# A change to a kernel

A Trainium2 kernel in Tile. Each change is traced through the code before it is run; then its result is given, and at the end why.

## The inputs

From the reference program:

~~~python
kernel_name = 'mk_flamingo_gated_d2_seqx_r4_8e3410'
~~~

The reference program's inputs, by name, type and shape:

~~~text
x: float32 [16, 100, 256]
ctx_1024: float32 [16, 361, 256]
g_xattn: float32 [2]
g_ffn: float32 [2]
L0_xattn_wq: float32 [256, 256]
L0_xattn_bq: float32 [256]
L0_xattn_wk: float32 [256, 256]
L0_xattn_bk: float32 [256]
L0_xattn_wv: float32 [256, 256]
L0_xattn_bv: float32 [256]
L0_xattn_wo: float32 [256, 256]
L0_xattn_bo: float32 [256]
L0_xattn_w1: float32 [256, 1024]
L0_xattn_b1: float32 [1024]
L0_xattn_w2: float32 [1024, 256]
L0_xattn_b2: float32 [256]
L0_xattn_g1: float32 [256]
L0_xattn_be1: float32 [256]
L0_xattn_g2: float32 [256]
L0_xattn_be2: float32 [256]
L0_ffn_gate_w: float32 [256, 8]
L0_ffn_gate_b: float32 [8]
L0_ffn_w1: float32 [8, 256, 512]
L0_ffn_b1: float32 [8, 512]
L0_ffn_w2: float32 [8, 256, 512]
L0_ffn_b2: float32 [8, 512]
L0_ffn_wg: float32 [8, 512, 512]
L0_ffn_bg: float32 [8, 512]
L0_ffn_w3: float32 [8, 512, 256]
L0_ffn_b3: float32 [8, 256]
L1_xattn_Wq_w: float32 [256, 256]
L1_xattn_Wq_b: float32 [256]
L1_xattn_Wk_w: float32 [256, 256]
L1_xattn_Wk_b: float32 [256]
L1_xattn_Wv_w: float32 [256, 256]
L1_xattn_Wv_b: float32 [256]
L1_xattn_Wo_w: float32 [256, 256]
L1_xattn_Wo_b: float32 [256]
L1_ffn_norm_scale: float32 [256]
L1_ffn_wg: float32 [256, 16]
L1_ffn_bg: float32 [16]
L1_ffn_w1: float32 [16, 256, 512]
L1_ffn_b1: float32 [16, 512]
L1_ffn_w2: float32 [16, 256, 256]
L1_ffn_b2: float32 [16, 256]
~~~

## The kernel

This version passes the check below. Parts that the changes do not touch are left out, as marked.

~~~python
from contextlib import ExitStack
import concourse.bass as bass
import concourse.tile as tile
from concourse import mybir
from concourse._compat import with_exitstack
F32 = mybir.dt.float32
I32 = mybir.dt.int32
SP = mybir.EngineType.SP
PE, DVE = mybir.EngineType.PE, mybir.EngineType.DVE
AF = mybir.ActivationFunctionType
ALU = mybir.AluOpType
AX = mybir.AxisListType
PSUM = bass.MemoryType.PSUM
P = 128
B, T, S, D = 16, 100, 361, 256
H, HD = 16, 16
GB = 2
GT = GB * T
PRE = [range(b, b + GB) for b in range(0, B, GB)]
POST = PRE[:-1] + [range(b, b + 1) for b in PRE[-1]]
QT = 4 * T
DFF0, DFF = 1024, 512
E0, K0 = 8, 2
E1, K1, I1 = 16, 4, 256
EPS = 1e-5
LIMIT, ALPHA = 7.0, 1.702
FAR = 3.0e38
NTOK = B * T
BLK = 256
REGION = -(-NTOK // BLK) * BLK
def more_of(ne, k):
    return (NTOK * k - ne) // BLK
def likely_of(ne, k):
    return -(-(2 * NTOK * k - ne * BLK) // (2 * BLK))
NM0, NM1 = more_of(E0, K0), more_of(E1, K1)
NL0, NL1 = likely_of(E0, K0), likely_of(E1, K1)
KCH = [(0, 128), (128, 128), (256, S - 256)]
ROWS = ["bv0", "bo0", "b2", "g1", "be1", "g2", "be2", "bv1", "bo1", "ns"]
COLS = {}
# ... lines 40 to 44 left out
NCOLS = _at
NSMALL = 4 + E0 + E1
# ... lines 47 to 77 left out
):
    nc = tc.nc
    cp = ctx.enter_context(tc.tile_pool(name="const", bufs=1))
    wp = ctx.enter_context(tc.tile_pool(name="weights", bufs=2))
    xtp = ctx.enter_context(tc.tile_pool(name="xt", bufs=3))
    actp = ctx.enter_context(tc.tile_pool(name="act", bufs=6))
    tok = ctx.enter_context(tc.tile_pool(name="tok", bufs=8))
    sm = ctx.enter_context(tc.tile_pool(name="small", bufs=3))
    ps1 = ctx.enter_context(tc.tile_pool(name="ps1", bufs=4, space=PSUM))
    def big_ps(name):
        return ps2.tile([P, 2, 512], F32, tag="big", name=name)
    def one_ps(name):
        return ps1.tile([P, 512], F32, tag="one", name=name)
    def one_big(name):
        return ps2.tile([P, 2, BLK], F32, tag="big", name=name)
    def act(name):
        return actp.tile([P, 4, QT], F32, tag="act", name=name)
    def half(name):
        return actp.tile([P, 4, GT], F32, tag="half", bufs=4, name=name)
# ... lines 97 to 100 left out
    def attention_turn(n):
        nonlocal kvp, ps2
        turn.close()
        ps2 = turn.enter_context(
            tc.tile_pool(name=f"ps2a{n}", bufs=2 - n, space=PSUM, reuse_waits="tile")
        )
        kvp = turn.enter_context(tc.tile_pool(name=f"kv{n}", bufs=2, reuse_waits="tile"))
        vpads.clear()
        maxes.clear()
        for m in range(2 + n):
            v = kvp.tile([P, 3, H, 32], F32, tag=f"v{m}", bufs=1, name=f"v{n}_{m}")
            if n == 0:
                t = kvp.tile([T, 4, 32], F32, tag=f"mx{m}", bufs=1, name=f"mx{m}")
# ... lines 114 to 118 left out
    def experts_turn(n):
        nonlocal blk, ps2, midp
        turn.close()
        if n == 0:
            midp = mid.enter_context(tc.tile_pool(name="mid", bufs=1))
        else:
            mid.close()
        ps2 = turn.enter_context(tc.tile_pool(name=f"ps2e{n}", bufs=2, space=PSUM, reuse_waits="tile"))
        blk = turn.enter_context(tc.tile_pool(name=f"block{n}", bufs=3, reuse_waits="tile"))
    xall = cp.tile([T, B, D], F32, tag="x", name="x")
    xs = [xall[:, b, :] for b in range(B)]
    nc.sync.dma_start(xall[:, 0:GB, :], x[0:GB].rearrange("b t d -> t b d"))
    col = cp.tile([P, NCOLS], F32, tag="col", name="col")
    nc.gpsimd.dma_start(col, cols)
    con = cp.tile([P, 2 * P + E0 * E0 + E1 * E1], F32, tag="con", name="con")
# ... lines 134 to 136 left out
    before = {
        E0: con[:, 2 * P : 2 * P + E0 * E0],
        E1: con[:, 2 * P + E0 * E0 : 2 * P + E0 * E0 + E1 * E1],
    }
    small = cp.tile([P, NSMALL], F32, tag="smallrow", name="smallrow")
    nc.gpsimd.dma_start(small, smalls.partition_broadcast(P))
    rowt = {}
    def spread_rows(first, last, queue):
        t = cp.tile([P, last - first, D], F32, tag=f"row{first}", name=f"row{first}")
        queue.dma_start(t, rows[first:last].partition_broadcast(P))
        for k in range(first, last):
            rowt[ROWS[k]] = t[:, k - first, :]
    spread_rows(0, 2, nc.gpsimd)
    spread_rows(6, 7, nc.gpsimd)
    eps = cp.tile([P, 1], F32, tag="eps", name="eps")
    nc.vector.memset(eps, EPS)
    mhalf = cp.tile([P, 1], F32, tag="mhalf", name="mhalf")
    nc.vector.memset(mhalf, -0.5)
    eps2 = cp.tile([P, 1], F32, tag="eps2", name="eps2")
    nc.vector.memset(eps2, EPS * EPS)
    def rw(name, n=T):
        return rowt[name][:n]
    def cl(name, k):
        s, n = COLS[name]
        assert k < n
        return col[:, s + k : s + k + 1]
    def loaded(pool, tag, w, shape, **how):
        t = pool.tile([P, *shape], F32, tag=tag, name=f"{tag}_0", **how)
        nc.sync.dma_start(t, w.rearrange("(c p) f -> p c f", p=P))
        return t
    def context(b, name):
        cx = (midp or kvp).tile([P, 2, S], F32, tag="ctx", bufs=2, name=f"ctx_{name}")
        dma = nc.sync.dma_start(cx, ctxT[b].rearrange("(c p) s -> p c s", p=P))
        return cx, dma
    def biases_16(t, name, queue):
        for c in range(2):
            for u in range(2):
                k = COLS[name][0] + 2 * c + u
                at_rows = cols[:, k : k + 1].rearrange("(i r) o -> i r o", r=32)[:, 0:HD]
                queue.dma_start(t[64 * u : 64 * u + 64, c : c + 1], at_rows)
    def packed(w, to):
        return to.rearrange("p c (h d) -> p c h d", d=HD), w.rearrange("p c (h r) -> p c h r", r=32)[:, :, :, 0:HD]
# ... lines 179 to 182 left out
    bias_16 = cp.tile([P, 2, 2], F32, tag="bias0", name="bias0_16")
# ... lines 184 to 188 left out
    wk_16 = wp.tile([P, 2, D], F32, tag="w3", name="wk0_16")
    nc.vector.tensor_copy(*packed(wk, wk_16))
    k_16 = [wp.tile([P, 2, S], F32, tag=t, name=f"k_16_{t}") for t in ("w1", "w2")]
    rest = wp.tile([P, 1024], F32, tag="w2", name="wq0_16")
# ... lines 193 to 195 left out
    q_16 = wp.tile([P, 2, 512], F32, tag="w1", name="q_16")
    q_16 = [q_16[:, m, 0 : 2 * GT].rearrange("p (c q) -> p c q", c=2) for m in range(2)]
    kts = [kvp.tile([P, 4, S], F32, tag=f"kt{m}", bufs=1, name=f"kt0_{m}") for m in range(2)]
    qzs = [half(f"q_0_{m}") for m in range(2)]
    hs = [half(f"h_0_{m}") for m in range(2)]
    wo = wp.tile([P, 2, D], F32, tag="wo", name="wo0", bufs=1)
    w1 = wp.tile([P, 2, DFF0], F32, tag="wg", name="fw1")
    w2 = wp.tile([P, DFF0 // P, D], F32, tag="wg", name="fw2")
    def load_others():
        nc.sync.dma_start(xall[:, GB : 2 * GB, :], x[GB : 2 * GB].rearrange("b t d -> t b d"))
        spread_rows(2, 6, nc.sync)
        wo_rows = wo0.rearrange("(c h r) f -> h r c f", c=2, h=8)
        for h in range(8):
            nc.sync.dma_start(wo[HD * h : HD * (h + 1)], wo_rows[h, 0:HD])
    def load_later():
        nc.sync.dma_start(w1, fw1.rearrange("(c p) f -> p c f", p=P))
        nc.sync.dma_start(w2, fw2.rearrange("(c p) f -> p c f", p=P))
        nc.sync.dma_start(xall[:, 2 * GB :, :], x[2 * GB :].rearrange("b t d -> t b d"))
        spread_rows(7, 9, nc.sync)
    g0 = cp.tile([P, 2, E0], F32, tag="gate0", name="gate0")
    nc.gpsimd.dma_start(g0, gate0.rearrange("(c p) e -> p c e", p=P))
    g1 = cp.tile([P, 2, E1], F32, tag="gate1", name="gate1")
    nc.gpsimd.dma_start(g1, gate1.rearrange("(c p) e -> p c e", p=P))
    nscol = cp.tile([P, 2], F32, tag="nscol", name="nscol")
# ... lines 220 to 222 left out
    b3 = cp.tile([E0, D], F32, tag="b3", name="b3")
    nc.gpsimd.dma_start(b3, mb3)
    b2e = cp.tile([E1, D], F32, tag="b2e", name="b2e")
    nc.gpsimd.dma_start(b2e, eb2)
    tg = cp.tile([P, 4], F32, tag="tg", name="tg")
    nc.scalar.activation(tg, small[:, 0:4], AF.Tanh)
    def gated_row(name):
        nc.vector.tensor_scalar(rw(name), rw(name), tg[:T, 0:1], None, ALU.mult)
    def counted(name, shape, pattern, base=0, channel=0):
        n = cp.tile(shape, I32, tag="counted", name=f"{name}_i")
        nc.gpsimd.iota(n, pattern=pattern, base=base, channel_multiplier=channel)
        f = cp.tile(shape, F32, tag=name, name=name)
        nc.gpsimd.tensor_copy(f, n)
        return f
    tokid = counted("tokid", [P, B], [[T, B]], channel=1)
    padid = counted("padid", [P, BLK // P], [[P, BLK // P]], base=NTOK, channel=1)
    steps = counted("steps", [P, REGION // BLK], [[BLK, REGION // BLK]])
    ordinal = counted("ordinal", [P, max(NM1, E1)], [[1, max(NM1, E1)]])
    earlier = counted("earlier", [T, T], [[1, T]], channel=-1)
    nc.gpsimd.tensor_scalar(earlier, earlier, 0.0, None, ALU.is_gt)
    ones = cp.tile([T, P], F32, tag="ones", name="ones")
    nc.gpsimd.memset(ones, 1.0)
    padrow = cp.tile([P, BLK // P, D + 1 + E1], F32, tag="padrow", name="padrow")
    nc.gpsimd.memset(padrow, 0.0)
    nc.gpsimd.tensor_copy(padrow[:, :, D], padid)
    class Experts:
        def __init__(self, layer, ne, k, nm, naccs, scale=None):
            self.layer, self.ne, self.k, self.nm, self.scale = layer, ne, k, nm, scale
            self.width = D + 1 + ne
            self.rows = tc.dram_tile([ne * REGION + BLK, self.width], F32, name=f"rows{layer}")
            self.accs = [tc.dram_tile([NTOK + BLK, D], F32, name=f"acc{layer}_{n}") for n in range(naccs)]
            self.firsts = counted(f"firsts{layer}", [P, ne], [[REGION, ne]], base=1)
            self.masks = cp.tile([T, B, ne], F32, tag=f"masks{layer}", name=f"masks{layer}")
            self.scatters, self.seen = [], None
        def cleared(self, e):
            h = BLK // P
            pad = padrow[:, :, : self.width]
            n = REGION // BLK if e < self.ne else 1
            at = self.rows[e * REGION : e * REGION + n * BLK, :]
            at = at.rearrange("(r h p) c -> p h r c", p=P, h=h)
            return [
                nc.sync.dma_start(at[:, m], pad[:, m, None, :].to_broadcast([P, n, self.width])) for m in range(h)
            ]
        def zeroed(self):
            return [
                nc.sync.dma_start(
                    acc[0:NTOK, :].rearrange("(r p) d -> p r d", p=64),
                    padrow[:64, 0, None, :D].to_broadcast([64, NTOK // 64, D]),
                )
                for acc in self.accs[1:]
            ]
        def based(self, b):
            nc.sync.dma_start(self.accs[0][b * T : (b + 1) * T, :], xs[b])
        def sums(self, n, bs):
            return self.accs[n][bs.start * T : bs.stop * T, :].rearrange("(b t) d -> t b d", t=T)
        def noted(self, bs, rest, name):
            if self.seen is None:
                self.seen = sm.tile([T, GB, self.ne], F32, tag=f"seen{self.layer}", name=f"seen{self.layer}")
                nc.vector.memset(self.seen[:, 0, :], 0.0)
            t = self.seen
            self.seen = sm.tile([T, GB, self.ne], F32, tag=f"seen{self.layer}", name=f"seen_{name}")
            n = len(bs)
            for j in range(n):
                to = t[:, j + 1, :] if j + 1 < n else self.seen[:, 0, :]
                nc.vector.scalar_tensor_tensor(to, rest[:, j, :], -FAR, t[:, j, :], ALU.is_equal, ALU.add)
            return t
        def placed(self, bs, seen, name):
            ne, k, n = self.ne, self.k, len(bs)
            pp = one_ps(f"place_{name}")
            flat = "p j e -> p (j e)"
# ... lines 293 to 305 left out
            toi = sm.tile([T, GB, k], I32, tag="toi", name=f"toi_{name}")
# ... lines 307 to 322 left out
        def planned(self):
            ne, nm, layer = self.ne, self.nm, self.layer
            pc = one_ps(f"count{layer}")
            sums = sm.tile([T, ne], F32, tag="sums", bufs=1, name=f"sums{layer}")
            nc.vector.tensor_reduce(sums, self.masks.rearrange("p b e -> p e b"), AX.X, ALU.add)
            nc.tensor.matmul(pc[:, :ne], ones, sums, start=True, stop=True)
            cnt = blk.tile([P, ne], F32, tag="cnt", bufs=1, name=f"cnt{layer}")
            nc.vector.tensor_copy(cnt, pc[:, :ne])
            def work(name, *dims):
                n = 1
                for d in dims:
                    n *= d
                t = act(name).rearrange("p a q -> p (a q)")[:, :n]
                if len(dims) == 1:
                    return t
                return t.rearrange("p (a b) -> p a b", a=dims[0])
            ns = REGION // BLK - 1
            w = work(f"w0_{layer}", ne, ns)
            nc.vector.tensor_tensor(
                w,
                cnt[:, :, None].to_broadcast([P, ne, ns]),
                steps[:, None, 1:].to_broadcast([P, ne, ns]),
                ALU.is_gt,
            )
            nblk = blk.tile([P, ne], F32, tag="nblk", bufs=1, name=f"nblk{layer}")
# ... lines 348 to 355 left out
            lo = blk.tile([P, ne], F32, tag="lo", bufs=1, name=f"lo{layer}")
            nc.vector.tensor_reduce(lo, w, AX.X, ALU.add)
            hi = blk.tile([P, ne], F32, tag="hi", bufs=1, name=f"hi{layer}")
            nc.vector.tensor_tensor(hi, lo, nblk, ALU.add)
            self.of = of = blk.tile([P, nm, ne], F32, tag=f"of{layer}", bufs=1, name=f"of{layer}")
# ... lines 361 to 366 left out
            tab = blk.tile([P, 2 * nm + 1], F32, tag=f"tab{layer}", bufs=1, name=f"tab{layer}")
# ... lines 368 to 374 left out
            some = blk.tile([P, nm], F32, tag="some", bufs=1, name=f"some{layer}")
# ... lines 376 to 380 left out
            self.tab = cp.tile([1, 2 * nm + 1], I32, tag=f"tabi{layer}", name=f"tabi{layer}")
            nc.vector.tensor_copy(self.tab, tab[0:1])
        def value(self, at, most, engines):
            return nc.values_load(
                self.tab[0:1, at : at + 1], engines=engines, min_val=0, max_val=most,
                skip_runtime_bounds_check_because="computed from counts: an expert, a row, a count of blocks",
            )
        def fetched(self, i):
# ... lines 389 to 394 left out
            xg = blk.tile([P, 2, self.width], F32, tag="xg", bufs=4, name=f"xg{self.layer}_{i}")
# ... lines 396 to 398 left out
            for sent in self.scatters:
                tc.add_manual_dep(
# ... lines 401 to 405 left out
        def opened(self, i, xg):
# ... lines 407 to 409 left out
            else:
                w = blk.tile([P, 2, ne], F32, tag="wsel", name=f"wsel_{name}")
                of = self.of[:, i - ne, None, :].to_broadcast([P, 2, ne])
                nc.vector.tensor_tensor(w, xg[:, :, D + 1 :], of, ALU.mult)
                gt = blk.tile([P, 2], F32, tag="gt", name=f"bgt_{name}")
                nc.vector.tensor_reduce(gt, w, AX.X, ALU.add)
            ids = blk.tile([P, 2], I32, tag="ids", bufs=6, name=f"ids_{name}")
# ... lines 417 to 422 left out
            xt = blk.tile([P, 2, BLK], F32, tag="bxt", name=f"bxt_{name}")
# ... lines 424 to 431 left out
        def biases(self, i, names, nf):
            ne, ns = self.ne, len(names)
            at = COLS[names[0]][0]
            every = col[:, at : at + ns * ne * nf].rearrange("p (s e f) -> p s e f", s=ns, e=ne)
            if i < ne:
                return lambda s, f: every[:, s, i, f : f + 1]
            w = blk.tile([P, ns, nf, ne], F32, tag="bsel", name=f"bsel{self.layer}_{i}")
            of = self.of[:, i - ne, None, None, :].to_broadcast([P, ns, nf, ne])
            nc.vector.tensor_tensor(w, every.rearrange("p s e f -> p s f e"), of, ALU.mult)
            t = blk.tile([P, ns, nf], F32, tag="bias", name=f"bias{self.layer}_{i}")
            nc.vector.tensor_reduce(t, w, AX.X, ALU.add)
            return lambda s, f: t[:, s, f : f + 1]
        def closed(self, i, py, gt, ids):
            name = f"{self.layer}_{i}"
            y = blk.tile([P, 2, D], F32, tag="by", bufs=6, name=f"by_{name}")
# ... lines 447 to 450 left out
            for h in range(2):
                added = nc.gpsimd.indirect_dma_start(
                    out=self.accs[i % len(self.accs)][:, :],
                    out_offset=bass.IndirectOffsetOnAxis(ap=ids[:, h : h + 1], axis=0),
                    in_=y[:, h, :],
# ... lines 456 to 461 left out
    def normed(tiles, outs, name):
        n = len(tiles)
        st = sm.tile([T, n, 6], F32, tag="st", name=f"st_{name}")
        mv = sm.tile([T, n, 2], F32, tag="mv", name=f"mv_{name}")
# ... lines 466 to 468 left out
        rs = sm.tile([T, n], F32, tag="rs", name=f"rs_{name}")
# ... lines 470 to 474 left out
    def transposed(t, xt, j, name):
        pt = one_ps(f"tr_{name}")
        ptv = pt[:, 0 : 2 * T].rearrange("p (c q) -> p c q", c=2)
        for c in range(2):
            nc.tensor.transpose(ptv[:, c, :], t[:, c * P : (c + 1) * P], ident[:T, :T])
        nc.scalar.copy(xt[:, :, j * T : (j + 1) * T], ptv)
    def padded(to, t):
        for j in range(8):
            i, u = j % 4, j // 4
            last = nc.sync.dma_start(to[32 * i : 32 * i + HD, u::2], t[HD * j : HD * j + HD])
        return last
    def all_of(steps):
        while True:
            try:
                next(steps)
            except StopIteration as end:
                return end.value
    STOP = object()
    def weave_all(main, fills, loose, ratio):
# ... lines 494 to 506 left out
        rest = []
        for steps in parked + queue:
            if any(steps is f for f in fills):
                for _ in steps:
                    pass
            else:
                rest.append(steps)
        return rest
    def weave(main, fills, loose, ratio, due=0.0):
        queue, parked = [*loose, *fills], []
        for t in chain((0.0,), main):
            queue, parked = parked + queue, []
            due += 1.8 if t is None else ratio * t
            while due > 0 and queue:
                t = next(queue[0], STOP)
                if t is STOP:
                    queue.pop(0)
                elif t is None:
                    parked.append(queue.pop(0))
                else:
                    due -= t
        queue = parked + queue
        while any(steps is f for f in fills for steps in queue):
            queue = [steps for steps in queue if next(steps, STOP) is not STOP]
        return queue
    def keys0(b):
        kc, cx = k_16[b % 2], at[b]["cx"]
        at[b]["kt"] = kts[b % 2]
        for c in range(2):
            ps = one_ps(f"kps_0_{b}_{c}")
            for hc in range(2):
                nc.tensor.matmul(
                    ps[:, :S], wk_16[:, hc, c * P : (c + 1) * P], cx[:, hc, :], start=(hc == 0), stop=(hc == 1)
                )
            nc.scalar.activation(kc[:, c, :], ps[:, :S], AF.Identity, bias=bias_16[:, 0, c : c + 1])
            yield 1.4
    def placed0(b):
        return padded(kts[b % 2], k_16[b % 2])
    def values0(b):
        me, cx = at[b], at[b].pop("cx")
        me["vp"] = vp = vpads[b % len(vpads)]
        for kc, (k0, kn) in enumerate(KCH):
            ps = one_ps(f"vps_0_{b}_{kc}")
# ... lines 550 to 589 left out
    def routed(ex, g, xt, gw, bias0, gate):
        ne, k, name = ex.ne, ex.k, f"{ex.layer}_{g}"
        bs = POST[g]
        n = len(bs)
        pl = one_ps(f"lg_{name}")
        def part(i):
            return pl[:T, i * n * ne : (i + 1) * n * ne].rearrange("p (j e) -> p j e", j=n)
# ... lines 597 to 607 left out
        best = sm.tile([T, GB, 8], F32, tag="best", name=f"best_{name}")[:, :n]
# ... lines 609 to 619 left out
        top = sm.tile([T, GB], F32, tag="top", name=f"top_{name}")[:, :n]
# ... lines 621 to 623 left out
        gates = sm.tile([T, GB, ne], F32, tag="gates", name=f"gates_{name}")[:, :n]
# ... lines 625 to 628 left out
    def add_biases(gates, bias, ne, g, name):
        pt = one_ps(f"gt_{name}")
        bs = POST[g]
        n = len(bs)
        for j in range(n):
            nc.tensor.transpose(pt[:ne, j * T : (j + 1) * T], gates[:, j, :], ident[:T, :T])
        gt = sm.tile([E1, GT], F32, tag="gt", name=f"gt_{name}", bufs=2)
# ... lines 636 to 671 left out
        more = ex.value(2 * ex.nm, ex.nm, mybir.ALL_ENGINES)
        with tc.If(more > likely):
            run(range(ex.ne + likely, ex.ne + ex.nm))
    qts, xns = {}, {}
    starts, hiddens = {}, {}
    def prepare0(g):
        bs = PRE[g]
        ts = [tok.tile([T, D], F32, tag="xn", bufs=8, name=f"xn0_{b}") for b in bs]
        yield from normed([xs[b] for b in bs], ts, f"a0_{g}")
        xns.update(zip(bs, ts))
    def start0(g):
        while PRE[g][0] not in xns:
            yield None
        xt = xtp.tile([P, 2, GT], F32, tag="xt", name=f"xt0_{g}")
        for j, b in enumerate(PRE[g]):
            transposed(xns[b], xt, j, f"a0_{b}")
            nc.gpsimd.tensor_tensor(xns[b], xns[b], rw("bo0"), ALU.add)
            nc.gpsimd.tensor_tensor(xs[b], xs[b], rw("be2"), ALU.add)
            yield 0.4
        ps, to = one_ps(f"qps_0_{g}"), q_16[g % 2]
        for c in range(2):
            for hc in range(2):
                nc.tensor.matmul(
                    ps[:, c * GT : (c + 1) * GT], wq_16[:, hc, c * P : (c + 1) * P], xt[:, hc, :],
                    start=(hc == 0), stop=(hc == 1),
                )
            nc.scalar.activation(to[:, c, :], ps[:, c * GT : (c + 1) * GT], AF.Identity, bias=bias_16[:, 1, c : c + 1])
            yield 0.8
        padded(qzs[g % 2], to)
    def query(b):
        return qzs[b // GB % 2][:, :, b % GB * T : (b % GB + 1) * T]
    def maxima0(b):
        name, me = f"0_{b}", at[b]
        kt, q, mx = me["kt"], query(b), maxes[b % 2]
        for c in range(4):
            ps = [big_ps(f"mx_{name}_{c}_{pr}") for pr in range(2)]
            for i in range(4):
                r = 32 * i
                nc.tensor.matmul(
                    ps[i // 2][:T, i % 2, :S], q[r : r + 32, c, :], kt[r : r + 32, c, :], start=True, stop=True
                )
            for pr in range(2):
                nc.vector.tensor_reduce(
                    mx[:, 2 * pr : 2 * pr + 2, HD + c], ps[pr][:T, :, :S], AX.X, ALU.max
                )
            yield 1.0
    def lowered0(b):
        name, me = f"0_{b}", at[b]
        pm = one_ps(f"mt_{name}")
        nc.tensor.transpose(pm[:, :T], maxes[b % 2].rearrange("p i r -> p (i r)"), ident[:T, :T])
        me["qf"] = qf = kvp.tile([P, 4, T], F32, tag="qf", name=f"qf_{name}")
        nc.vector.tensor_tensor(qf, query(b), pm[:, None, :T].to_broadcast([P, 4, T]), ALU.subtract)
        yield 0.2
    def scores0(b):
        name, me = f"0_{b}", at[b]
        me["es"] = es = []
        for kc, (_, kn) in enumerate(KCH):
            e = act(f"e_{name}_{kc}")
            ps = scores(me["kt"], me["qf"], kc, name)
            for pr in range(2):
                nc.scalar.activation(
                    e[:kn, 2 * pr : 2 * pr + 2, :], ps[pr][:kn, :, :QT], AF.Exp, scale=HD**-0.5
                )
            yield 1.0
            es.append(e)
    def weighted0(b):
        name, me = f"0_{b}", at[b]
        po = yield from weighted(me["es"], me["vp"], name)
        me["ct"] = ct = kvp.tile([P, QT], F32, tag="ct", name=f"ct_{name}")
        nc.scalar.copy(ct, po[:, :QT])
    def divided0(b):
        name, ct = f"0_{b}", at[b]["ct"]
        pd = one_ps(f"den_{name}")
        nc.tensor.matmul(pd[:, :QT], spread, ct, start=True, stop=True)
        rd = kvp.tile([P, 4, T], F32, tag="qf", name=f"rd_{name}")
        rd = rd.rearrange("p c q -> p (c q)")
        nc.vector.reciprocal(rd, pd[:, :QT])
        nc.vector.tensor_tensor(ct, ct, rd, ALU.mult)
        to, ct = ct_16[b % 2], ct.rearrange("p (c q) -> p c q", c=4)
        for j in range(8):
            i, u = j % 4, j // 4
            nc.sync.dma_start(to[HD * j : HD * j + HD], ct[32 * i : 32 * i + HD, u::2])
        yield 0.7
    def projected0(b):
        pj = one_ps(f"op_0_{b}")[:T, :D]
        for c in range(2):
            nc.tensor.matmul(pj, ct_16[b % 2][:, c, :], wo[:, c, :], start=(c == 0), stop=(c == 1))
        nc.vector.tensor_tensor(xns[b], pj, xns[b], ALU.add)
        at[b] = None
        yield 1.7
    ffns, routes, settling = {}, {}, {}
    def normalised0(g):
        bs = POST[g]
        while at[bs[-1]] is not None:
            yield None
        ys = [tok.tile([T, D], F32, tag="y", bufs=5, name=f"y0_{b}") for b in bs]
        yield from normed([xns[b] for b in bs], ys, f"b0_{g}")
        for y in ys:
            nc.gpsimd.tensor_tensor(y, y, rw("g1"), ALU.mult)
            nc.gpsimd.tensor_tensor(y, y, rw("be1"), ALU.add)
        hiddens[g] = ys
    def hidden0(g):
        ys = hiddens.pop(g)
    def hidden0(g):
        while g not in hiddens:
            yield None
        ys = hiddens.pop(g)
        yt = xtp.tile([P, 2, GT], F32, tag="xt", name=f"yt0_{g}")
        n = len(ys)
        for j in range(n):
            transposed(ys[j], yt, j, f"b0_{POST[g][j]}")
            nc.gpsimd.tensor_tensor(ys[j], ys[j], rw("b2"), ALU.add)
            yield 0.4
        for f in range(8):
            ps = one_ps(f"h0_{g}_{f}")
            for hc in range(2):
                nc.tensor.matmul(
                    ps[:, : n * T],
                    w1[:, hc, f * P : (f + 1) * P],
                    yt[:, hc, : n * T],
                    start=(hc == 0),
                    stop=(hc == 1),
                )
            nc.scalar.activation(hs[f // 4][:, f % 4, : n * T], ps[:, : n * T], AF.Relu, bias=cl("b1", f))
            yield 0.8
        ffns[g] = ys
    def ffn0(g):
        while g not in ffns:
            yield None
        bs = POST[g]
        ys = ffns.pop(g)
        if len(bs) == 1:
            ps = one_ps(f"f0_{g}")[:T, :D]
            for f in range(8):
                nc.tensor.matmul(ps, hs[f // 4][:, f % 4, 0:T], w2[:, f, :], start=(f == 0), stop=(f == 7))
                if f % 4 == 3:
                    yield 1.7
            nc.vector.tensor_tensor(ys[0], ps, ys[0], ALU.add)
        else:
            ps = one_ps(f"f0_{g}")[:, : 2 * GT].rearrange("p (c q) -> p c q", c=2)
            for c in range(2):
                for f in range(8):
                    nc.tensor.matmul(
                        ps[:, c, :], w2[:, f, c * P : (c + 1) * P], hs[f // 4][:, f % 4, :], start=(f == 0), stop=(f == 7)
                    )
                    if f % 4 == 3:
                        yield 1.5
            ft = xtp.tile([P, 2, GT], F32, tag="xt", name=f"ft0_{g}")
            nc.scalar.copy(ft, ps)
            yield None
            for j, y in enumerate(ys):
                pt = one_ps(f"ft0_{g}_{j}")
                for c in range(2):
                    nc.tensor.transpose(pt[:T, c * P : (c + 1) * P], ft[:, c, j * T : (j + 1) * T], ident)
                nc.vector.tensor_tensor(y, pt[:T, :D], y, ALU.add)
                yield 0.4
        settling[g] = ys
    def settle0(g):
        while g not in settling:
            yield None
        bs, ys = POST[g], settling.pop(g)
        yield from normed(ys, ys, f"c0_{g}")
        for j, b in enumerate(bs):
            nc.gpsimd.tensor_tensor(ys[j], ys[j], rw("g2"), ALU.mult)
            nc.gpsimd.tensor_tensor(xs[b], xs[b], ys[j], ALU.add)
        yield None
        yield None
        rows = [tok.tile([T, ex0.width], F32, tag="xr", bufs=6, name=f"xr0_{b}") for b in bs]
        yield from normed([xs[b] for b in bs], [t[:, :D] for t in rows], f"m0_{g}")
        routes[g] = rows
    def route0(g):
        while g not in routes or g and (g - 1, 0) not in routes:
            yield None
        rows = routes[g]
        xt = xtp.tile([P, 2, GT], F32, tag="xt", name=f"xt1_{g}")
        for j, b in enumerate(POST[g]):
            transposed(rows[j], xt, j, f"m0_{b}")
            yield 0.4
        routes[g] = rows, *(yield from routed(ex0, g, xt, g0, 4, 2))
        routes[g, 0] = True
    def send0(g):
        while g not in routes or len(routes[g]) != 3:
            yield None
        bs = POST[g]
        rows, gates, seen = routes.pop(g)
        toi = yield from ex0.placed(bs, seen, f"0_{g}")
        for j, b in enumerate(bs):
            for _ in ex0.sent(b, rows[j], gates[:, j, :], toi[:, j, :]):
                pass
        yield from add_biases(gates, b3, E0, g, f"m0_{g}")
        for b in bs:
            ex0.based(b)
    def chain(*steps):
        for n in steps:
            yield from n
    def turn_of(groups, n, steps, s):
        for g, bs in enumerate(groups):
            if bs[-1] + n == s:
                return steps(g)
        return None
    with tc.manual_schedule(engines={PE, DVE}):
        all_of(keys0(0))
        all_of(prepare0(0))
        s0 = COLS["bk0"][0]
        nc.vector.tensor_copy(kts[0], col[:, s0 : s0 + 4, None].to_broadcast([P, 4, S]))
        first = placed0(0)
        gated_row("be2")
        for m in range(2):
            nc.gpsimd.memset(qzs[m], 0.0)
        all_of(start0(0))
        load_others()
        for m, engine in enumerate((nc.vector, nc.gpsimd)):
            engine.memset(vpads[m], 0.0)
            engine.memset(vpads[m][:, :, :, HD : HD + 1], 1.0)
            engine.memset(maxes[m], 0.0)
        nc.vector.tensor_copy(kts[1], col[:, s0 : s0 + 4, None].to_broadcast([P, 4, S]))
        gated_row("g2")
        all_of(prepare0(1))
        for c in range(2):
            nc.vector.tensor_scalar(g1[:, c, :], g1[:, c, :], nscol[:, c : c + 1], None, ALU.mult)
        loose = []
        for s in range(B + 1):
            first, second, fill1, fill2 = [], [], [], []
            if 0 <= s - 1 < B:
                first.append(scores0(s - 1))
            if 0 <= s - 2 < B - 1:
                fill1.append(divided0(s - 2))
            if s + 1 < B:
                fill1.append(keys0(s + 1))
            if s < B:
                fill1.append(values0(s))
            loose = weave(chain(*first), [chain(*fill1)], loose, 2.2, 0.7)
            if s + 1 < B:
                placed0(s + 1)
            if s + 2 < B:
                at[s + 2]["cx"], last = context(s + 2, f"0_{s + 2}")
                if s == 0:
                    load_later()
                cleared = []
                for n in (2 * s, 2 * s + 1):
                    if n < E0:
                        cleared += ex0.cleared(n)
                    elif n < E0 + E1:
                        cleared += ex1.cleared(n - E0)
                if s == E0 // 2:
                    cleared += ex0.cleared(E0) + ex1.cleared(E1) + ex0.zeroed() + ex1.zeroed()
                for dma in cleared:
                    tc.add_manual_dep(
                        dma.ins, last.ins.name,
                        mybir.DependencyInfo(mybir.DependencyClass.NoSync, mybir.DependencyReason.SCHED_ONLY),
                        reason="what the attention needs comes first",
                    )
            if s < B:
                second.append(maxima0(s))
            if 0 <= s - 1 < B:
                second.append(weighted0(s - 1))
            if s == B:
                second += [divided0(s - 1), projected0(s - 1)]
            if s < B:
                second.append(lowered0(s))
            loose += filter(None, [turn_of(POST, 2, normalised0, s), turn_of(PRE, -4, prepare0, s)])
            fill2 = [
                projected0(s - 2) if 0 <= s - 2 < B else None,
                turn_of(POST, 5, send0, s),
                turn_of(POST, 3, ffn0, s),
                turn_of(PRE, -2, start0, s),
                turn_of(POST, 4, route0, s),
                turn_of(POST, 2, hidden0, s),
            ]
            loose = weave(chain(*second), [*filter(None, fill2)], loose, 2.2)
            loose += [settle0(g) for g in settling]
        g = len(POST) - 1
        last = (f(g) for f in (normalised0, hidden0, ffn0, settle0, route0, send0))
        left = [ffn0(g - 1), settle0(g - 1), route0(g - 2), route0(g - 1), send0(g - 2), send0(g - 1)]
        weave(chain(*last), left, loose, 0.3)
    experts_turn(0)
    NF = DFF // P
    m0 = [{} for _ in range(E0 + NM0)]
    def load0(i):
        one, m0[i]["xg"] = ex0.fetched(i)
        w1 = wp.tile([P, 2, DFF], F32, tag="w1", name=f"mw1_{i}")
        nc.sync.dma_start(w1, mw1[one].rearrange("o (c p) f -> p (o c) f", p=P))
        w2 = wp.tile([P, 2, DFF], F32, tag="w2", name=f"mw2_{i}")
        nc.sync.dma_start(w2, mw2[one].rearrange("o (c p) f -> p (o c) f", p=P))
        wg = wp.tile([P, NF, DFF], F32, tag="wg", name=f"mwg_{i}")
        nc.sync.dma_start(wg, mwg[one].rearrange("o (c p) f -> p (o c) f", p=P))
        w3 = wp.tile([P, NF, D], F32, tag="w3", name=f"mw3_{i}")
        nc.sync.dma_start(w3, mw3[one].rearrange("o (c p) f -> p (o c) f", p=P))
        m0[i]["w"] = w1, w2, wg, w3
    def open0(i):
        me = m0[i]
        me["xt"], me["gt"], me["ids"] = ex0.opened(i, me["xg"])
        me["bias"] = ex0.biases(i, ("m1", "m2", "mg"), NF)
    def in0(i):
        me = m0[i]
        xt, bias = me["xt"], me["bias"]
        w1, w2, _, _ = me["w"]
        me["z"] = z = act(f"z_{i}")
        for pr in range(2):
            pa = one_big(f"pa_{i}_{pr}")
            pb = one_big(f"pb_{i}_{pr}")
            for w, ps in ((w1, pa), (w2, pb)):
                for ff in range(2):
                    f = 2 * pr + ff
                    for hc in range(2):
                        nc.tensor.matmul(
                            ps[:, ff, :], w[:, hc, f * P : (f + 1) * P], xt[:, hc, :], start=(hc == 0), stop=(hc == 1)
                        )
            for ff in range(2):
                f = 2 * pr + ff
                nc.scalar.activation(z[:, f, :BLK], pa[:, ff, :], AF.Identity, bias=bias(0, f))
                nc.vector.scalar_tensor_tensor(
                    z[:, f, :BLK], pb[:, ff, :], bias(1, f), z[:, f, :BLK], ALU.add, ALU.mult
                )
    def mid0(i):
        me = m0[i]
        z, wg, bias = me["z"], me["w"][2], me["bias"]
        me["s"] = s = act(f"s_{i}")
        for pr in range(2):
            ps = one_big(f"pg_{i}_{pr}")
            for ff in range(2):
                f = 2 * pr + ff
                for k in range(NF):
                    nc.tensor.matmul(
                        ps[:, ff, :], wg[:, k, f * P : (f + 1) * P], z[:, k, :BLK], start=(k == 0), stop=(k == NF - 1)
                    )
                nc.scalar.activation(s[:, f, :BLK], ps[:, ff, :], AF.Silu, bias=bias(2, f))
    def out0(i):
        me = m0[i]
        s, w3 = me["s"], me["w"][3]
        ps = one_ps(f"py_{i}")
        for h in range(2):
            for k in range(NF):
                nc.tensor.matmul(
                    ps[:, h * D : (h + 1) * D],
                    s[:, k, h * P : (h + 1) * P],
                    w3[:, k, :],
                    start=(k == 0),
                    stop=(k == NF - 1),
                )
        ex0.closed(i, ps, me["gt"], me["ids"])
        m0[i] = None
    bias1 = midp.tile([P, 2, 2], F32, tag="bias1", name="bias1")
    for n, name in enumerate(("bq1", "bk1")):
        biases_16(bias1[:, n, :], name, nc.gpsimd)
    which = midp.tile([P, 2], I32, tag="which", name="which")
    nc.gpsimd.iota(which, pattern=[[HD, 2]], base=0, channel_multiplier=1)
    nc.vector.tensor_scalar(which, which, HD, None, ALU.bitwise_and)
    mine = midp.tile([P, 2], F32, tag="mine", name="mine")
    nc.vector.tensor_scalar(mine, which, 0.0, None, ALU.is_equal)
    bias_q = midp.tile([P, 2, 2], F32, tag="bias_q", name="bias_q")
    for par in range(2):
        nc.vector.tensor_scalar(bias_q[:, par, :], bias1[:, 0, :], mine[:, par : par + 1], None, ALU.mult)
    w_l1 = {}
    def meanwhile():
        wo = wp.tile([P, 4, D], F32, tag="wo", name="wo1", bufs=1)
        for name, tag, w in (("wk", "w2", wk1), ("wq", "w1", wq1)):
            t = wp.tile([P, 2, 2 * D], F32, tag=tag, name=f"{name}1")
            nc.sync.dma_start(t, w.rearrange("(c p) f -> p c f", p=P))
            w_l1[name] = to = midp.tile([P, 2, D], F32, tag=f"{name}_16", name=f"{name}_16")
            nc.gpsimd.tensor_copy(*packed(t, to))
        nc.sync.dma_start(wo[:, 2:4, :], wv1.rearrange("(c p) f -> p c f", p=P))
        wo_rows = wo1.rearrange("(c h r) f -> h r c f", c=2, h=8)
        for h in range(8):
            nc.sync.dma_start(wo[HD * h : HD * (h + 1), 0:2, :], wo_rows[h, 0:HD])
        w_l1["wv"], w_l1["wo"] = wo[:, 2:4, :], wo[:, 0:2, :]
        w_l1["cx"] = [context(b, f"1_{b}")[0] for b in range(2)]
    in_blocks(ex0, NL0, load0, open0, (in0, mid0, out0), meanwhile)
    for bs in (slice(0, 2), slice(2, 4), slice(4, 8), slice(8, 12), slice(12, 16)):
        nc.sync.dma_start(xall[:, bs, :], ex0.sums(0, bs))
    attention_turn(1)
    wq, wk, wv, wo = (w_l1[n] for n in ("wq", "wk", "wv", "wo"))
    at = [{} for _ in range(B)]
    starts = {}
    def scaled(to, t, by, plus):
        nc.scalar.activation(to, t, AF.Identity, bias=plus, scale=by)
    def norms1(post, pre):
        outs = [] if post is None else POST[post]
        ins = [] if pre is None else PRE[pre]
        no, ni = len(outs), len(ins)
        name = f"{post}_{pre}"
        while any(at[b] for b in outs):
            yield None
        st = sm.tile([T, 2 * GB, 6], F32, tag="st1", name=f"st1_{name}")
        mv = sm.tile([T, 2 * GB, 2], F32, tag="mv1", name=f"mv1_{name}")
        for j, b in enumerate([*outs, *ins]):
            nc.vector.bn_stats(st[:, j, :], xs[b])
            nc.vector.bn_aggr(mv[:, j, :], st[:, j, :])
        rs = sm.tile([T, 3 * GB], F32, tag="rs1", name=f"rs1_{name}")
        if no:
            nc.scalar.activation(rs[:, 0:no], mv[:, 0:no, 1], AF.Sqrt, bias=eps2[:T], scale=1.0 + EPS)
        nc.scalar.activation(rs[:, no : 2 * no + ni], mv[:, : no + ni, 1], AF.Sqrt, bias=eps[:T])
        yield None
        nc.vector.reciprocal(rs[:, : 2 * no + ni], rs[:, : 2 * no + ni])
        nb = sm.tile([T, 3 * GB], F32, tag="nb1", name=f"nb1_{name}")
        if no:
            in_turn(nc.gpsimd.tensor_tensor(nb[:, 0:no], mv[:, 0:no, 0], rs[:, 0:no], ALU.mult))
        in_turn(nc.gpsimd.tensor_tensor(
            nb[:, no : 2 * no + ni], mv[:, : no + ni, 0], rs[:, no : 2 * no + ni], ALU.mult
        ))
        in_turn(nc.gpsimd.tensor_scalar(nb[:, : 2 * no + ni], nb[:, : 2 * no + ni], -1.0, None, ALU.mult))
        if no:
            by = sm.tile([T, 2, GB], F32, tag="by1", name=f"by1_{name}")
            in_turn(nc.gpsimd.tensor_scalar(by[:, 0, :no], rs[:, no : 2 * no], tg[:T, 3:4], 1.0, ALU.mult, ALU.add))
            in_turn(nc.gpsimd.tensor_scalar(by[:, 1, :no], nb[:, no : 2 * no], tg[:T, 3:4], None, ALU.mult))
            routes[post] = ns = []
            for j, b in enumerate(outs):
                t = tok.tile([T, ex1.width], F32, tag="xr", bufs=6, name=f"xr1_{b}")
                scaled(t[:, :D], xs[b], rs[:, j : j + 1], nb[:, j : j + 1])
                scaled(xs[b], xs[b], by[:, 0, j : j + 1], by[:, 1, j : j + 1])
                ns.append(t)
        if ni:
            starts[pre] = ts = []
            for j, b in enumerate(ins, 2 * no):
                t = tok.tile([T, D], F32, tag="xn", bufs=8, name=f"xn2_{b}")
                scaled(t, xs[b], rs[:, j : j + 1], nb[:, j : j + 1])
                ts.append(t)
    def start1(g):
        while g not in starts:
            yield None
        yield None
        xt = xtp.tile([P, 2, GT], F32, tag="xt", name=f"xt2_{g}")
        for j, t in enumerate(starts.pop(g)):
            transposed(t, xt, j, f"a1_{PRE[g][j]}")
            yield 0.5
        yield None
        qts[g] = qt = half(f"q_1_{g}").rearrange("p (c u) z -> p c (u z)", u=2)
        for c in range(2):
            pc = one_ps(f"qps_1_{g}_{c}")[:, :GT]
            for hc in range(2):
                nc.tensor.matmul(pc, wq[:, hc, c * P : (c + 1) * P], xt[:, hc, :], start=(hc == 0), stop=(hc == 1))
            for par in range(2):
                nc.scalar.activation(
                    qt[:, c, par : 2 * GT : 2], pc, AF.Identity,
                    bias=bias_q[:, par, c : c + 1], scale=mine[:, par : par + 1],
                )
            yield 1.5
    def keys_values1(b):
        name, me = f"1_{b}", at[b]
        cx = me.pop("cx")
        me["kt"] = kt = kvp.tile([P, 2, S], F32, tag="kt", name=f"kt_{name}")
        for c in range(2):
            ps = one_ps(f"kps_{name}_{c}")
            for hc in range(2):
                nc.tensor.matmul(ps[:, :S], wk[:, hc, c * P : (c + 1) * P], cx[:, hc, :], start=(hc == 0), stop=(hc == 1))
            nc.scalar.activation(kt[:, c, :], ps[:, :S], AF.Identity, bias=bias1[:, 1, c : c + 1])
            yield 1.4
        me["vp"] = vp = vpads[b % len(vpads)]
        for kcs in ((0, 1), (2,)):
            ps = one_ps(f"vps_{name}_{kcs[0]}").rearrange("p (k d) -> p k d", d=D)
            kn = KCH[kcs[0]][1]
            for n, kc in enumerate(kcs):
                k0, _ = KCH[kc]
                for hc in range(2):
                    nc.tensor.matmul(
                        ps[:kn, n, :], cx[:, hc, k0 : k0 + kn], wv[:, hc, :], start=(hc == 0), stop=False
                    )
                nc.tensor.matmul(ps[:kn, n, :], ones[0:1, :kn], rw("bv1", 1), start=False, stop=True)
                yield 1.5
            n = len(kcs)
            nc.scalar.copy(
                vp[:kn, kcs[0] : kcs[0] + n].rearrange("p k (j a) (t d) -> p (k j) (a t) d", a=2, t=2)[:, :, 0:4:3, :],
                ps[:kn, :n, :].rearrange("p k (j a d) -> p (k j) a d", a=2, d=HD),
            )
    tails, sending, pooled = [], [], []
    def in_turn(inst, scatter=False):
        for other in pooled[:1] if scatter else pooled:
            tc.add_manual_dep(
                inst.ins, other.ins.name,
                mybir.DependencyInfo(mybir.DependencyClass.NoSync, mybir.DependencyReason.SCHED_ONLY),
                reason="the order of GpSimd's work",
            )
        if not scatter:
            pooled.clear()
        pooled.append(inst)
    def send_some(most):
        while sending and most:
            dma = next(sending[0], None)
            if dma is None:
                sending.pop(0)
            else:
                in_turn(dma, scatter=True)
                most -= 1
    def softmax_tail(b, e, t, kn, name):
        hs = sm.tile([P, T], F32, tag="hs", name=f"hs_{name}")
        nc.vector.tensor_reduce(
            hs[:kn], t[:kn].rearrange("p g (q a) -> p q g a", a=2), AX.XY, ALU.add
        )
        nc.vector.reciprocal(hs[:kn], hs[:kn])
        ev = e[:kn].rearrange("p g (q a) -> p g q a", a=2)
        in_turn(nc.gpsimd.tensor_tensor(ev, ev, hs[:kn, None, :, None].to_broadcast([kn, 8, T, 2]), ALU.mult))
    def scores1(b):
# ... lines 1164 to 1167 left out
        for kc, (k0, kn) in enumerate(KCH):
            ps = ps2.tile([P, 8, 256], F32, tag="four", name=f"sc_{name}_{kc}")
# ... lines 1170 to 1179 left out
            mm = sm.tile([P, T], F32, tag="mm", name=f"mm_{name}_{kc}")
# ... lines 1181 to 1191 left out
            if kc != 2:
                t = sm.tile([P, 4, 2 * T], F32, tag="pairs", bufs=2, name=f"pairs_{name}_{kc}")
# ... lines 1194 to 1200 left out
    def weighted1(b):
# ... lines 1202 to 1220 left out
        me["ct"] = ct = kvp.tile([P, 2, T], F32, tag="ct", name=f"ct_{name}")
        nc.scalar.copy(ct, po[:, : 2 * T].rearrange("p (c q) -> p c q", c=2))
    def projected1(b):
        yield None
        ct, ps = at[b]["ct"], one_ps(f"op_1_{b}")
        for c in range(2):
            nc.tensor.matmul(ps[:T, :D], ct[:, c, :], wo[:, c, :], start=(c == 0), stop=False)
        nc.tensor.matmul(ps[:T, :D], ones[0:1, :T], rw("bo1", 1), start=False, stop=True)
        nc.vector.scalar_tensor_tensor(xs[b], ps[:T, :D], tg[:T, 1:2], xs[b], ALU.mult, ALU.add)
        at[b] = None
        yield 1.1
    def route1(g):
        while g not in routes:
            yield None
        yield None
        rows = routes[g]
        xt = xtp.tile([P, 2, GT], F32, tag="xt", name=f"xt3_{g}")
        for j, b in enumerate(POST[g]):
            transposed(rows[j], xt, j, f"m1_{b}")
            yield 0.5
        yield None
        routes[g] = rows, *(yield from routed(ex1, g, xt, g1, 4 + E0, 3))
    def send1(g):
        bs = POST[g]
        yield None
        while len(routes[g]) != 3:
            yield None
        rows, gates, seen = routes.pop(g)
        toi = yield from ex1.placed(bs, seen, f"1_{g}")
        for j, b in enumerate(bs):
            sending.append(ex1.sent(b, rows[j], gates[:, j, :], toi[:, j, :]))
        yield from add_biases(gates, b2e, E1, g, f"m1_{g}")
        for b in bs:
            ex1.based(b)
    with tc.manual_schedule(engines={PE, DVE}):
# ... lines 1256 to 1262 left out
        for s in range(B + 4):
            main, fills = [], []
            norms = turn_of(POST, 2, lambda g: (g,), s), turn_of(PRE, -4, lambda g: (g,), s)
            norms = norms1(*((g or (None,))[0] for g in norms)) if any(norms) else None
            loose += filter(None, [turn_of(POST, 3, route1, s), turn_of(POST, 4, send1, s)])
            if s < B:
                main.append(scores1(s))
# ... lines 1270 to 1272 left out
                if 0 <= s - 2 < B:
                    fills.append(projected1(s - 2))
                fills += [norms, turn_of(PRE, -3, start1, s)]
                if 0 <= s - 1 < B:
                    fills.append(weighted1(s - 1))
# ... lines 1278 to 1286 left out
            if s >= B:
                for left in loose:
                    all_of(left)
                loose = []
                send_some(GB * K1)
    experts_turn(1)
    m1 = [{} for _ in range(E1 + NM1)]
    def load1(i):
        one, m1[i]["xg"] = ex1.fetched(i)
        w1 = wp.tile([P, 2, 2, I1], F32, tag="w1", name=f"ew1_{i}")
        nc.sync.dma_start(w1, ew1[one].rearrange("o (c p) a f -> p (o c) a f", p=P))
        w2 = wp.tile([P, 2, D], F32, tag="w3", name=f"ew2_{i}")
        nc.sync.dma_start(w2, ew2[one].rearrange("o (c p) f -> p (o c) f", p=P))
        m1[i]["w"] = w1, w2
    def open1(i):
        me = m1[i]
        me["xt"], me["gt"], me["ids"] = ex1.opened(i, me["xg"])
        me["bias"] = ex1.biases(i, ("ea", "eb"), 2)
# ... lines 1305 to 1361 left out
    def headed(w):
        r = np.zeros((*w.shape[:-1], H, 32), f)
        r[..., :HD] = w.reshape(*w.shape[:-1], H, HD)
        return r.reshape(*w.shape[:-1], H * 32)
    def column(v):
        return v.reshape(-1, P).T
    def key_bias(v):
        r = column(headed(v)).copy()
        for c in range(4):
            r[HD + c :: 32, c] = 1.0
        return r
# ... lines 1373 to 1417 left out
def kernel(**inputs):
# ... lines 1419 to 1423 left out
    for name, v in _arrays(inputs).items():
        v = np.ascontiguousarray(v)
        arrays[f"in_{name}"] = v
        args.append(nc.dram_tensor(f"in_{name}", v.shape, mybir.dt.from_np(v.dtype), kind="ExternalInput").ap())
    args.append(nc.dram_tensor("out_x", (B, T, D), F32, kind="ExternalOutput").ap())
# ... lines 1429 to 1433 left out
~~~

## The check

Each version is built for the chip and then run in the instruction-level simulator with its race detector on. The run must end, and the outputs must be finite and agree with the reference within bounds. A version can fail by a data race, a semaphore race, a deadlock, NaN or inf, wrong values, a read of memory that it has not written, or a refusal by the build. The simulator fills memory that was never written with NaN and refuses most reads of bytes that still belong to an earlier tile. Tile gives a tile its slot at its first write; tiles of one tag take their slots in the order in which the code first writes them, while other ready work may be reordered; a deadlock over slots is found when the kernel is built. The race detector takes semaphore waits and drains, with what follows from them, as order. Queue order serves between TensorE's matmuls and transposes, except in the row-tile case below; on another engine it does not order a compute instruction's write after an earlier compute instruction's read, whatever the distance. It also counts as data races, when nothing orders them, two engines on one PSUM bank and 32-partition quadrant, reads included; two matmuls from different row tiles of one tiling mode into one bank and quadrant; and two Pool instructions in which different Q7 cores both read or both write the same 16 partitions, the cores being counted from each operand's start partition. A wait on an engine's compute instruction covers its earlier compute instructions. Most reads of SBUF or PSUM bytes last written under another tensor's name are refused, padding included.

## Change 1, to the kernel above

~~~diff
--- before.py
+++ after.py
@@ -869,6 +869,8 @@
             if bs[-1] + n == s:
                 return steps(g)
         return None
+    def later(n, steps, s):
+        return turn_of(POST[:-3], n + 1, steps, s) or turn_of([[-9]] * (len(POST) - 3) + POST[-3:], n, steps, s)
     with tc.manual_schedule(engines={PE, DVE}):
         all_of(keys0(0))
         all_of(prepare0(0))
@@ -932,17 +934,17 @@
             loose += filter(None, [turn_of(POST, 2, normalised0, s), turn_of(PRE, -4, prepare0, s)])
             fill2 = [
                 projected0(s - 2) if 0 <= s - 2 < B else None,
-                turn_of(POST, 5, send0, s),
-                turn_of(POST, 3, ffn0, s),
+                later(5, send0, s),
+                later(3, ffn0, s),
                 turn_of(PRE, -2, start0, s),
-                turn_of(POST, 4, route0, s),
-                turn_of(POST, 2, hidden0, s),
+                later(4, route0, s),
+                later(2, hidden0, s),
             ]
             loose = weave(chain(*second), [*filter(None, fill2)], loose, 2.2)
             loose += [settle0(g) for g in settling]
         g = len(POST) - 1
         last = (f(g) for f in (normalised0, hidden0, ffn0, settle0, route0, send0))
-        left = [ffn0(g - 1), settle0(g - 1), route0(g - 2), route0(g - 1), send0(g - 2), send0(g - 1)]
+        left = [ffn0(g - 1), settle0(g - 1), route0(g - 2), route0(g - 1), send0(g - 3), send0(g - 2), send0(g - 1)]
         weave(chain(*last), left, loose, 0.3)
     experts_turn(0)
     NF = DFF // P
~~~

### Trace

1. Hunks. (a) `later(n, steps, s)` is new: `POST[:-3]` gets offset n+1, and the last three groups keep n behind placeholders `[[-9]]`. (b) In `fill2`, `send0`, `ffn0`, `route0` and `hidden0` move onto `later`. Tags touched through lifetimes: "y" (5), "xr" (6), "xt" (3), "seen" and "gates" (3), PSUM "one" (4), and the fixed `hs` tiles. (c) `left` gains `send0(g - 3)`. No shape or operand changes.

2. Does every group run exactly once? POST has nine groups: 0..6 are pairs, 7 is [14], 8 is [15]. The placeholder gives -9+n, at most -4, so it never equals s. Its length len(POST)-3 = 6 keeps the indices 6, 7, 8 right.
 - hidden0: s=4,6,..,14 for g=0..5, then 15 and 16 for 6 and 7.
 - ffn0: 5,7,..,15, then 16 for 6; 7 is in `left`.
 - route0: 6,..,16 for 0..5; 6 and 7 are in `left`.
 - send0: 7,..,15 for 0..4; 5 would be at 17, outside `range(B + 1)`, and `send0(g - 3)` is 5; 6 and 7 follow in `left`.

 The two arms of `or` never match at one s (12+n is followed by 13+n). Coverage is complete.

3. Can a fill wait for ever in `while any(steps is f ...)`? At s=16 `route0(5)` needs `routes[5]`. `ffn0(5)` ends at s=15, so `settle0(5)` is in `loose`, and that loop steps loose entries too. `(4, 0)` was set at s=14. `hidden0(7)` needs `normalised0(7)`, which is loose at 16 and needs `projected0(14)`, a fill of that s. No endless wait.

4. Is `hs` overwritten too early? A middle trip: hidden0(2) at 8, ffn0(2) at 9, hidden0(3) at 10; clean. At s=15 `ffn0(5)` and `hidden0(6)` share a weave. ffn0 stands earlier and yields None only after its last matmul and `nc.scalar.copy(ft, ps)`, so hidden0 is not reached sooner by the budget loop. In the round-robin tail, ffn0's third step has read `hs[0]` for c=1 before hidden0's third step writes `hs[0][:, 0]`. Its fourth reads `hs[1]`, which hidden0 reaches four steps later. The reads come first.

5. Tag "y", 5 slots. normalised0(g+1) at 2g+5 joins g: four tiles. Group g-1 is settled by s=2g+4, forced by route0(g-1). At s=16: two of g=5, two of g=6, one of g=7, making five. Group 8 comes after settle0(5), which route0(5) forces. It fits.

6. Tags "xt" and "one". On odd s ffn0 and start0 now meet; on even s route0 and hidden0. At s=16 ft, xt1_5 and yt0_7 make three of three. PSUM held across yields in the tail: send's tile, ffn's `ps`, start's `ps`, leaving one of four for a transpose; `po` belongs to main, which has ended by then. In the budget loop start0 is reached only once ffn0 has left the head. No circular wait appears.

7. Tag "xr", 6 slots: in the final weave rows of 5, 6, 7, 8 are 2+2+1+1 = 6. Group 4 was sent at 15. It fits exactly.

8. Tags "seen" and "gates", 3 slots, with DVE in code order: can route0(7)'s `noted` need the tile that send0(5) still reads? route0(7) needs settle0(7), which starts only after ffn0(7). In that same pass route0(6) and route0(7) yield None and send0(5) is reached, several passes before settle0(7) can finish its two `yield None` and two `normed` calls. So send0(5) starts first.

9. The tighter one: route0(8) writes a new "seen" and "gates", so send0(6) must have started and send0(5) must be past its reads of `gates`. Main's None yields give 1.8 each: settle8 alone has at least two, and route0(8) adds one for each turn it waits on `(7, 0)`. During the early passes only send0(5) is ready to spend them. Costs in `placed`, `add_biases`, `routed` and `normed` are left out, so the exact slack cannot be formed. The printed budget appears to cover send0(5) before route0(8).

10. Data order: `noted` still runs for g in increasing order through `(g - 1, 0)`. `based` for group 5 comes inside the last weave, before `experts_turn(0)`. Values are unchanged.

11. Weighing: no certain fault. The only possible one is a slot deadlock in the final weave over "gates" or "seen". The riskiest new access is send0(5)'s late read of its `seen` and `gates`, closed by its place in `left` ahead of send0(6) while route0(7) still waits on settle0(7). The forecast is that the version passes.

Verdict before the run: it passes the check (chance of passing: 80 in 100).

### Result

The version passed the check.

## Why change 1 passed

A near version produced NaN or inf:

~~~text
NonfiniteError: acc0_0_180 has 51200 nan elements, 50%
~~~

From that version to this one:

~~~diff
--- before.py
+++ after.py
@@ -945,5 +945,5 @@
         g = len(POST) - 1
         last = (f(g) for f in (normalised0, hidden0, ffn0, settle0, route0, send0))
-        left = [ffn0(g - 1), settle0(g - 1), route0(g - 2), route0(g - 1), send0(g - 2), send0(g - 1)]
+        left = [ffn0(g - 1), settle0(g - 1), route0(g - 2), route0(g - 1), send0(g - 3), send0(g - 2), send0(g - 1)]
         weave(chain(*last), left, loose, 0.3)
     experts_turn(0)
~~~

The easiest break is coverage of group 5, `POST[5]` = batches 10 and 11. `later(5, send0, s)` gives it offset 6, so it matches at s = 11 + 6 = 17, but `range(B + 1)` ends at 16. The loop therefore never builds `send0(5)`. Here g = 8, so `send0(g - 3)` in `left` is `send0(5)`, and the final weave drains every fill before `experts_turn(0)`.

The near version lacks that entry. No other printed call runs `ex0.based(b)` for 10 and 11, and `zeroed` skips accumulator 0 (`self.accs[1:]`). Those 2·100 rows of 256 stay unwritten: 51200 elements, the number in the message. The 50% fits the read `ex0.sums(0, bs)` with `slice(8, 12)`: 400·256 = 102400. That read is likely the one; the message names only the tensor. The deciding rules are the loop bound, from the code, and the checker's NaN fill of unwritten memory.

Before the change, offset 5 put group 5 at s = 16, inside the loop, so `left` needed only groups 6 and 7. In the new version hidden0, ffn0 and route0 of group 5 fall at 14, 15 and 16, so send0 is the only stage pushed out.

On a chip. No chip run of this version is shown, and a pass in the simulator leaves that open.

The trace in hindsight. Step 2 decided it: "5 would be at 17, outside `range(B + 1)`, and `send0(g - 3)` is 5". The near run confirms that this entry is what keeps group 5.

Step 9 is false in "only send0(5) is ready to spend them": `ffn0(7)` is ready too, since `hidden0(7)`, a fill drained at s = 16, sets `ffns[7]`, and it leads `left`.

Step 11 ranked a slot wait as the riskiest access; the unwritten rows of `based`, touched in step 10, were the real danger. Steps 6, 8 and 9 leaned on left-out `weighted`, `placed`, `normed` and `routed`. The pass settles that no slot deadlock is met in this build.

To carry over. When a pipeline stage is moved to a later turn of a bounded loop, compute the turn of every group, and check that each one past the last turn is named in the drain list after the loop.
